# A change to a kernel

A Trainium2 kernel in raw Bass. Each change is traced through the code before it is run; then its result is given, and at the end why.

## The inputs

The reference program's inputs, by name, type and shape:

~~~text
x: float32 [8, 128, 256]
fside_S2_0: float32 [128]
ctx_2048: float32 [8, 128, 256]
mask_SxS2_bc0: bool [128, 128]
mask_BxS2_bk0: bool [8, 128]
L0_attn_Wq: float32 [256, 256]
L0_attn_Wk: float32 [256, 256]
L0_attn_Wv: float32 [256, 256]
L0_attn_Wo: float32 [256, 256]
L0_attn_bo: float32 [256]
L0_xattn_k: float32 [16, 256]
L0_ffn_shared_w1: float32 [2, 256, 176]
L0_ffn_shared_b1: float32 [2, 176]
L0_ffn_shared_w2: float32 [2, 176, 256]
L0_ffn_shared_b2: float32 [2, 256]
L0_ffn_routed_w1: float32 [16, 256, 176]
L0_ffn_routed_b1: float32 [16, 176]
L0_ffn_routed_w2: float32 [16, 176, 256]
L0_ffn_routed_b2: float32 [16, 256]
L0_ffn_centroids: float32 [16, 256]
L0_ffn_bias: float32 [16]
L1_attn_Wq: float32 [256, 256]
L1_attn_bq: float32 [256]
L1_attn_Wk: float32 [256, 256]
L1_attn_bk: float32 [256]
L1_attn_Wv: float32 [256, 256]
L1_attn_bv: float32 [256]
L1_attn_Wo: float32 [256, 256]
L1_attn_bo: float32 [256]
L1_xattn_Wq: float32 [256, 256]
L1_xattn_bq: float32 [256]
L1_xattn_Wk: float32 [64, 256]
L1_xattn_bk: float32 [64]
L1_xattn_Wv: float32 [64, 256]
L1_xattn_bv: float32 [64]
L1_xattn_Wo: float32 [256, 256]
L1_xattn_bo: float32 [256]
L1_ffn_router_w: float32 [32, 256]
L1_ffn_e_bias: float32 [32]
L1_ffn_W_gate: float32 [32, 256, 128]
L1_ffn_W_up: float32 [32, 256, 128]
L1_ffn_W_down: float32 [32, 128, 256]
L1_ffn_shared_gate: float32 [256, 256]
L1_ffn_shared_up: float32 [256, 256]
L1_ffn_shared_down: float32 [256, 256]
~~~

## The kernel

This version passes the check below. Parts that the changes do not touch are left out, as marked.

~~~python
from contextlib import ExitStack
import concourse.bass as bass
from concourse import mybir
from concourse.alu_op_type import AluOpType as ALU
ACT = mybir.ActivationFunctionType
AX = mybir.AxisListType
F32 = mybir.dt.float32
BF16 = mybir.dt.bfloat16
F16 = mybir.dt.float16
U8 = mybir.dt.uint8
U16 = mybir.dt.uint16
P = 128
B = 8
D = 256
DC = D // P
T = B * P
EPS = 1e-5
NEG = -1.0e30
FAR = -3.0e38
HF = 512
NH = T // HF
CH, CI = 16, 8
NS, NR, FF, KR = 2, 16, 176, 4
# ... lines 24 to 27 left out
GROUP = 32
E1, I1, NG1, TKG, K1 = 32, 128, 8, 3, 4
CAP = -(-5 * T // (4 * E1))
SLOTS = E1 * CAP
SC = SLOTS // P
SCALE1 = 2.5
ESPAN = [(0, 11), (11, 22), (22, 32)]
WRING = 16
NSMALL = 157 + NB0 + 2 * DC * 64
NMASK = B * P + P
def decoder_kernel(nc, A, out):
    ctx = ExitStack()
    with ctx:
        def sb(name, shape, dt=F32):
            return ctx.enter_context(nc.sbuf_tensor(name, shape, dt))
        sems = {}
        def S(name):
            if name not in sems:
                sems[name] = ctx.enter_context(nc.semaphore(name))
            return sems[name]
        X = sb("X", [P, B, D])
        xn = sb("xn", [P, B, D])
        xnT = sb("xnT", [P, DC, T])
        CT = sb("CT", [P, B, D])
        ctxT = sb("ctxT", [P, DC, T])
        wr0 = sb("wr0", [P, 2064])
        VX = sb("VX", [P, B, 64])
        WTs = [sb(f"WT{i}", [P, 4, DC, D]) for i in range(2)]
# ... lines 56 to 60 left out
        before = sb("before", [P, P], BF16)
# ... lines 62 to 85 left out
        EW = R1[:, 0:WRING * 3 * D].rearrange("p (e w) -> p e w", e=WRING)
        R2 = sb("R2", [P, 16384])
        def four_parts(t):
            return t.bitcast(F16).rearrange("p (s c t) -> p s c t", s=4, c=DC)
# ... lines 90 to 92 left out
        QS = R2[:, 4096:8192].bitcast(F16).rearrange("p (g t) -> p g t", g=8)
# ... lines 94 to 99 left out
        VC = VCz[:, 16:2064].rearrange("p (b h e) -> p b h e", b=B, h=8)
# ... lines 101 to 133 left out
        rs0 = R2[:, o + 1600:o + 1600 + B * 16].rearrange("p (b e) -> p b e", b=B)
        Pm = R2[:, 0:B * SLOTS // 2].bitcast(F16).rearrange("p (b s) -> p b s", b=B)
        PmT = R2[:, 5120:5120 + SC * T // 2].bitcast(F16).rearrange("p (k t) -> p k t", k=SC)
        Xp = R2[:, 10240:10240 + 2 * SLOTS].bitcast(F16).rearrange("p (n c s) -> p n c s", n=2, c=DC)
        yT = R2[:, 12800:12800 + 2 * SLOTS].rearrange("p (c s) -> p c s", c=DC)
        Y2 = R2[:, 0:SC * D].bitcast(F16).rearrange("p (n k d) -> p n k d", n=2, k=SC)
        w3 = R2[:, 15360:15360 + B * 48].bitcast(F16).rearrange("p (b e) -> p b e", b=B)
        slot_of = R2[:, 15744:15744 + SC * E1].rearrange("p (k e) -> p k e", k=SC)
        wslot = R2[:, 16064:16064 + SC]
        rs1 = wr0[:, 0:256].rearrange("p (b e) -> p b e", b=B)
        sb1 = wr0[:, 256:512].rearrange("p (b e) -> p b e", b=B)
        mk1 = wr0[:, 512:512 + B * 36].rearrange("p (b e) -> p b e", b=B)
# ... lines 146 to 154 left out
        VP = sb("VP", [P, 4096])
        VS = VP[:, :].rearrange("p (b h e) -> p b h e", b=B, h=16)
        Pb = VP[:, 0:2048].rearrange("p (a h k) -> p a h k", a=2, h=8)
        PT = VP[:, 2048:4096].rearrange("p (a k) -> p a k", a=4)
# ... lines 159 to 170 left out
        gact = ctxT[:, 0, :].rearrange("p (n t) -> p n t", n=2)
        uact = ctxT[:, 1, :].rearrange("p (n t) -> p n t", n=2)
        hs = CT[:, :, :].rearrange("p b d -> p (b d)").rearrange("p (c t) -> p c t", c=DC)
        esig = xnT[:, 0, 0:640].rearrange("p (n s) -> p n s", n=4)
        ef = xnT[:, 1, 0:640].rearrange("p (n s) -> p n s", n=4)
        eh = xnT[:, 0, 640:960].bitcast(F16).rearrange("p (n a s) -> p n a s", n=2, a=2)
        def two_experts(t):
            return t[:, 0:2 * 3 * D].bitcast(F16).rearrange("p (e a w) -> p e a w", e=2, a=2)
        EW16 = [two_experts(t_) for t_ in (
            xn[:, :, :].rearrange("p b d -> p (b d)"),
            WTs[0][:, :, :, :].rearrange("p a c d -> p (a c d)"),
            ctxT[:, :, :].rearrange("p c t -> p (c t)"),
            Pb[:, :, :, :].rearrange("p a h k -> p (a h k)"),
            wr0,
            PT[:, :, :].rearrange("p a k -> p (a k)"))]
        PS = ctx.enter_context(nc.psum_tensor("PS", [P, 8, 512], F32))
        def bank(i, n=512, parts=P):
            return PS[0:parts, i, 0:n]
        qk_scr = [nc.dram_tensor(f"qk_scr{i}", (4, D, T), F16, kind="Internal").ap() for i in range(3)]
        SELF0 = dict(n="a0", pair=pair0, LM=LMs, H=16, dv=16, upb=2, wt=0, sc=0.25, qb=0, vb=None, ob=0, KS=KSa)
        SELF1 = dict(n="a1", pair=pair1, LM=LMs, H=16, dv=16, upb=2, wt=1, sc=0.25, qb=1, vb=1, ob=2, KS=KSb)
        CROSS = dict(n="ax", LM=LMs, H=32, dv=8, upb=4, wt=0, sc=float(8.0 ** -0.5), qb=2, vb=3, ob=4, KS=KSx)
        ATTENTIONS = [SELF0, SELF1, CROSS]
        def past(c, event):
            total = 0
            for a in ATTENTIONS[:ATTENTIONS.index(c)]:
                units = a["upb"] * B
                total += {"qk_ps": 2 * 4, "qk_hi": 2 * 4, "qk": 2 * 4, "stacked": 16 * 12, "parked": 16 * 4,
                          "s": units, "st": units, "pv": units, "nT": units, "t1": units, "att": units,
                          "lm": 2 * units, "mx": 2 * units, "exp": 2 * units}.get(event, B)
            return total
        def unit_heads(c, u):
            if c is CROSS:
                gh, rp = divmod(u % 4, 2)
                return [(4 * (4 * gh + j) + 2 * rp + k, 32 * (2 * rp + k), 24, 4 * gh + j)
                        for k in range(2) for j in range(4)]
            return [(8 * (u % 2) + 2 * j + k, 64 * k, 48, 4 * (u % 2) + j) for k in range(2) for j in range(4)]
        def mask_of(c, b):
            return xmask[:, b, :] if c is CROSS else causal[:, :]
        def kv_head(c, h):
            return h // 4 if c["n"] == "ax" else h
        def turned(stage, b):
            if stage in (1, 4, 5):
                return PS[:, 5, 256:512]
            return bank((2 if stage == 3 and b < 4 else {0: 6, 2: 4, 3: 6}[stage]) + b % 2, 256)
        GE = 4
        NGR = E1 // GE
        GS = GE * CAP
        block = ctx.enter_context(nc.Block())
        @block.sync
        def _(sp):
            def load(dst, src, sem, **kw):
                sp.dma_start(dst, src, **kw).then_inc(S(sem), 16)
            for b in range(B):
                load(X[:, b, :], A["x"][:, b, :], f"x_loaded{b}")
            load(ctxT[:, :, :], A["ctxT"], "ctxT_loaded")
            def stack_rows(scr, to, parts, c, half, sem):
                dv = c["dv"]
                tiles = 4 if c is CROSS else 2
                pitch = P // tiles
                ts = slice(half * HF, (half + 1) * HF)
                for tile in range(tiles):
                    for term, part in enumerate(parts):
                        row = pitch * tile + dv * term
                        if to is KSx:
                            src = scr[part, 0:64, ts].rearrange("(g d) t -> d g t", g=8)
                        else:
                            src = scr[part, :, ts].rearrange("(g s d) t -> s d g t", g=8, s=tiles)[tile]
                        sp.dma_start(to[row:row + dv, :, ts], src).then_inc(S(sem), 16)
            def stack(c):
                scr = qk_scr[ATTENTIONS.index(c)]
                for half in range(NH):
                    ts = slice(half * HF, (half + 1) * HF)
                    sp.wait_ge(S("att_qk_hi"), past(c, "qk_hi") + 4 * (half + 1))
                    sp.wait_ge(S("att_qk"), past(c, "qk") + 4 * (half + 1))
                    for part in range(4):
                        sp.dma_start(scr[part, :, ts].rearrange("(c p) t -> p c t", p=P),
                                     c["pair"][:, part, :, ts]).then_inc(S(f"att_parked{half}"), 16)
                    sp.wait_ge(S(f"att_parked{half}"), past(c, "parked") + 64)
                    stack_rows(scr, QS, (0, 0, 1), c, half, f"att_stacked{half}")
                    stack_rows(scr, c["KS"], (2, 3, 2), c, half, f"att_stacked{half}")
# ... lines 252 to 255 left out
            load(WTs[1][:, :, :, :], A["wt_a1"], "w_a1")
            sp.wait_ge(S("att_st"), 2 * B)
            load(W1[:, :, :], A["w1"], "w_e0")
            load(W2[:, :, :], A["w2"], "w_e0")
            load(b2cat[:, :], A["b2"], "b_e0")
            load(m8[:, :], A["masks"], "b_ax")
            sp.wait_ge(S("kx_lo"), NH)
            for part in range(2):
                sp.dma_start(qk_scr[2][2 + part, 0:64, :], kx[:, part, :]).then_inc(S("kx_parked"), 16)
            sp.wait_ge(S("att_proj"), B)
            load(WTs[0][:, :, :, :], A["wt_ax"], "w_ax")
            stack(SELF1)
            sp.wait_ge(S("w16_hi"), 2 * NH * NB0)
            sp.wait_ge(S("w16_lo"), 2 * NH * NB0)
            sp.wait_ge(S("kx_parked"), 32)
            for half in range(NH):
                stack_rows(qk_scr[2], KSx, (2, 3, 2), CROSS, half, f"kx_stacked{half}")
            def expert(e):
                sl = e % WRING
                load(EW[:, sl, :], A["experts"][:, e, :], f"ew{sl // GE}")
            for e in range(10):
                expert(e)
            for half in range(NH):
                ts = slice(half * HF, (half + 1) * HF)
                sp.wait_ge(S("qx_hi"), 2 * (half + 1))
                sp.wait_ge(S("qx_lo"), 2 * (half + 1))
                for part in range(2):
                    sp.dma_start(qk_scr[2][part, :, ts].rearrange("(c p) t -> p c t", p=P),
                                 qx[:, part, :, ts]).then_inc(S(f"qx_parked{half}"), 16)
                sp.wait_ge(S(f"qx_parked{half}"), 32)
                sp.wait_ge(S("att_st"), past(CROSS, "st") - B * (1 - half))
                stack_rows(qk_scr[2], QS, (0, 0, 1), CROSS, half, f"qx_stacked{half}")
            sp.wait_ge(S("att_proj"), 2 * B)
            load(WTs[1][:, :, :, :], A["wt_s1"], "w_s1")
            sp.wait_ge(S("att_st"), past(CROSS, "st") + 4 * B)
            for e in range(10, E1):
                if e >= WRING and e % GE == 0:
                    sp.wait_ge(S("cwA_lo"), (e - WRING) // GE + 1)
                    sp.wait_ge(S("cwB_lo"), (e - WRING) // GE + 1)
                expert(e)
            for b in range(B):
                sp.wait_ge(S("x_updated"), 5 * B + b + 1)
                sp.dma_start(out[:, b, :], X[:, b, :]).then_inc(S("stored"), 16)
            sp.wait_ge(S("stored"), 16 * B)
        @block.gpsimd
        def _(pool):
            chain = [0]
            def link(ins):
                chain[0] += 1
                ins.then_inc(S("pool_chain"), 1)
                pool.wait_ge(S("pool_chain"), chain[0])
            g = nc.gpsimd
            link(g.memset(mhalf[:, :], -0.5))
            def rstd_of(stage, b, n=1):
                pool.wait_ge(S("var_ready"), stage * B + b + n)
                link(g.tensor_scalar(veps[:, b:b + n], mv[:, b:b + n, 1], EPS, None, ALU.add))
                g.tensor_tensor(rstd[:, b:b + n], veps[:, b:b + n], mhalf[:, :].broadcast_to([P, n]),
                                ALU.pow).then_inc(S("rstd"), n)
            def band(t, v, lo, hi, pattern, mult=1, fill0=1.0):
                link(g.memset(v, 1.0))
                link(g.affine_select(out=v, in_=v, compare_op=ALU.is_ge, fill=0.0, base=lo,
                                     pattern=pattern, channel_multiplier=mult))
                return g.affine_select(out=v, in_=v, compare_op=ALU.is_ge, fill=0.0, base=hi,
                                       pattern=[[-s, n] for s, n in pattern], channel_multiplier=-mult)
# ... lines 320 to 322 left out
            def add_row(c, stage, b):
                pool.wait_ge(S("rows"), 16)
                pool.wait_ge(S("ln_done"), stage * B + b + 1)
                g.tensor_tensor(X[:, b, :], X[:, b, :], bbc[:, c["ob"], :], ALU.add).then_inc(S("x_biased"), 1)
            def spreads(c, stage, then=None):
                upb = c["upb"]
                U = upb * B
# ... lines 330 to 390 left out
            def flat(b):
                pool.wait_ge(S("ln_done"), 2 * B + b + 1)
                g.tensor_tensor(X[:, b, :], X[:, b, :], xn[:, b, :], ALU.add).then_inc(S("x_flat"), 1)
# ... lines 394 to 402 left out
            for i in range(NH * NB0):
                blk = i % NB0
                m = P if blk < NB0 - 1 else LAST0
                pool.wait_ge(S("w16_hi"), 2 * i + 2)
                g.tensor_tensor(w1s[:, i % 4, 1, :, 0:m], W1[:, :, blk * P:blk * P + m], w1s[:, i % 4, 0, :, 0:m],
                                ALU.subtract).then_inc(S("w16_lo"), 1)
                g.tensor_tensor(w2s[0:m, i % 4, 1, :], W2[0:m, blk, :], w2s[0:m, i % 4, 0, :],
                                ALU.subtract).then_inc(S("w16_lo"), 1)
                if i == NB0 + 2:
                    rstd_of(3, 0, 4)
# ... lines 413 to 416 left out
            spreads(CROSS, 4)
            pool.wait_ge(S("att_proj"), 3 * B)
            band(slot_of, slot_of, 0, CAP - 1, [[P, SC], [-CAP, E1]]).then_inc(S("slot_of"), 1)
            for b in range(B):
                pool.wait_ge(S("xs_hi"), b + 1)
                g.tensor_tensor(xs[1][:, b, :], xn[:, b, :], xs[0][:, b, :], ALU.subtract).then_inc(S("xs_lo"), 1)
            for j in range(NH * DC):
                half, ic = divmod(j, DC)
                pool.wait_ge(S("s_up"), j + 1)
                g.tensor_tensor(hs[:, ic, half * HF:(half + 1) * HF], gact[:, j % 2, :], uact[:, j % 2, :],
                                ALU.mult).then_inc(S("hs"), 1)
            for gr in range(NGR):
                pool.wait_ge(S("cwB_hi"), gr + 1)
                w = EW16[2 * (gr % 3) + 1]
                e = GE * gr % WRING + 2
                g.tensor_tensor(w[:, :, 1, :], EW[:, e:e + 2, :], w[:, :, 0, :], ALU.subtract).then_inc(S("cwB_lo"), 1)
        @block.scalar
        def _(act):
            s = nc.scalar
            chain = [0]
            def link(ins):
                chain[0] += 1
                ins.then_inc(S("act_chain"), 1)
                act.wait_ge(S("act_chain"), chain[0])
            def xnt(stage, b):
                act.wait_ge(S("xnT_ps"), stage * B + b + 1)
                s.activation(xnT[:, :, b * P:(b + 1) * P], turned(stage, b).rearrange("p (c t) -> p c t", c=DC),
                             ACT.Copy).then_inc(S("xnT_ready"), 1)
            def prepare(c, stage):
                act.wait_ge(S("small"), 16)
                i = 0
                for half in range(NH):
                    for b in range(4 * half, 4 * half + 4):
                        xnt(stage, b)
                    for w in range(2):
                        for cc in range(DC):
                            i += 1
                            act.wait_ge(S("att_qk_ps"), past(c, "qk_ps") + i)
                            s.activation(c["pair"][:, 2 * w, cc, half * HF:(half + 1) * HF], bank(2 * w + cc), ACT.Identity,
                                         bias=bcol[:, c["qb"], 2 * w + cc:2 * w + cc + 1]).then_inc(S("att_qk_hi"), 1)
            def cross_keys():
                for half in range(NH):
                    act.wait_ge(S("kx_ps"), half + 1)
                    s.activation(kx[:, 0, half * HF:(half + 1) * HF], bank(6 + half, parts=64), ACT.Identity,
                                 bias=bcol[0:64, 2, 2:3]).then_inc(S("kx_hi"), 1)
            def cross_queries(half):
                for cc in range(DC):
                    act.wait_ge(S("qx_ps"), DC * half + cc + 1)
                    s.activation(qx[:, 0, cc, half * HF:(half + 1) * HF], bank(2 * half + cc), ACT.Identity,
                                 bias=bcol[:, 2, cc:cc + 1]).then_inc(S("qx_hi"), 1)
            def attention(c, stage):
                n, H, dv, upb = c["n"], c["H"], c["dv"], c["upb"]
                cross = n == "ax"
                U = upb * B
# ... lines 471 to 524 left out
            def block_high(i):
                blk = i % NB0
                m = P if blk < NB0 - 1 else LAST0
                if i >= 4:
                    act.wait_ge(S("down0"), i - 3)
                s.activation(w1s[:, i % 4, 0, :, 0:m], W1[:, :, blk * P:blk * P + m], ACT.Copy).then_inc(S("w16_hi"), 1)
                s.activation(w2s[0:m, i % 4, 0, :], W2[0:m, blk, :], ACT.Copy).then_inc(S("w16_hi"), 1)
# ... lines 532 to 547 left out
            act.wait_ge(S("score1_ps"), 1)
            s.activation(rs1, bank(2, B * E1).rearrange("p (b e) -> p b e", b=B), ACT.Sigmoid).then_inc(S("score1"), 1)
            for b in range(B):
                s.activation(xs[0][:, b, :], xn[:, b, :], ACT.Copy).then_inc(S("xs_hi"), 1)
            def shared(j):
                act.wait_ge(S("s_ps"), j + 1)
                if j >= 2:
                    act.wait_ge(S("hs"), j - 1)
                s.activation(gact[:, j % 2, :], bank(4 + 2 * (j % 2)), ACT.Silu).then_inc(S("s_gate"), 1)
                s.activation(uact[:, j % 2, :], bank(5 + 2 * (j % 2)), ACT.Copy).then_inc(S("s_up"), 1)
            def high_parts(gr):
                act.wait_ge(S(f"ew{gr % 4}"), 16 * GE * (gr // 4 + 1))
                if gr == 0:
                    act.wait_ge(S("xs_lo"), B)
                elif gr == 1:
                    act.wait_ge(S("hs"), NH * DC)
                elif gr == 2:
                    act.wait_ge(S("wslot"), 2)
                else:
                    act.wait_ge(S("y_ps"), gr - 2)
                e = GE * gr % WRING
                s.activation(EW16[2 * (gr % 3)][:, :, 0, :], EW[:, e:e + 2, :], ACT.Copy).then_inc(S("cwA_hi"), 1)
            for j in range(NH * DC):
                shared(j)
            high_parts(0)
            high_parts(1)
            act.wait_ge(S("gather_ps"), 1)
            for k, (e0, e1) in enumerate(ESPAN):
                for dc in range(DC):
                    s.activation(Xp[:, 0, dc, e0 * CAP:e1 * CAP], bank(2 * k + dc, (e1 - e0) * CAP),
                                 ACT.Copy).then_inc(S("Xp_hi"), 1)
            for gr in range(NGR):
                act.wait_ge(S("eup_ps"), gr + 1)
                s.activation(esig[:, gr % 4, :], bank(gr % 2, GS), ACT.Silu).then_inc(S("esig"), 1)
                for k in ([gr] if gr < NGR - 1 else range(gr, SC)):
                    act.wait_ge(S("PmT_ps"), k + 1)
                    s.activation(PmT[:, k, :], PS[:, 6 + k % 2, :].bitcast(F16), ACT.Copy).then_inc(S("PmT"), 1)
                if gr + 2 < NGR:
                    high_parts(gr + 2)
            for k in range(SC):
                act.wait_ge(S("Y_ps"), k + 1)
                s.activation(Y2[:, 0, k, :], bank(4 + k % 4, D), ACT.Copy,
                             scale=wslot[:, k:k + 1]).then_inc(S("y_hi"), 1)
        @block.vector
        def _(dve):
            v = nc.vector
            chain = [0]
            def link(ins):
                chain[0] += 1
                ins.then_inc(S("dve_chain"), 1)
                dve.wait_ge(S("dve_chain"), chain[0])
            def variance(b):
                link(v.bn_stats(stats[:, b, :], X[:, b, :]))
                v.bn_aggr(mv[:, b, :], stats[:, b, :]).then_inc(S("var_ready"), 1)
            def add_to_x(b, src):
                x = X[:, b, :]
                v.tensor_tensor(x, x, src, ALU.add).then_inc(S("x_updated"), 1)
            def update(b, stage, src):
                add_to_x(b, src)
                if stage < 5:
                    dve.wait_ge(S("x_updated"), stage * B + b + 1)
                    variance(b)
            def normalise(stage, b):
                dve.wait_ge(S("rstd"), stage * B + b + 1)
                v.tensor_scalar(xn[:, b, :], X[:, b, :], mv[:, b, 0:1], rstd[:, b:b + 1], ALU.subtract,
                                ALU.mult).then_inc(S("ln_done"), 1)
# ... lines 614 to 648 left out
            def cross_keys():
                for half in range(NH):
                    ts = slice(half * HF, (half + 1) * HF)
                    dve.wait_ge(S("kx_hi"), half + 1)
                    v.scalar_tensor_tensor(kx[:, 1, ts], bank(6 + half, parts=64), bcol[0:64, 2, 2:3], kx[:, 0, ts],
                                           ALU.add, ALU.subtract).then_inc(S("kx_lo"), 1)
                dve.wait_ge(S("vx_ps"), 1)
                v.tensor_tensor(VX[:, :, :], bank(3).rearrange("p (b e) -> p b e", b=B),
                                bbc[:, 3, 0:64].unsqueeze(1).broadcast_to([P, B, 64]), ALU.add).then_inc(S("vx"), 1)
            def cross_values():
                link(v.memset(VCz, 0.0))
                v.memset(VC[:, :, :, 8:16], 1.0).then_inc(S("vc"), 1)
                dve.wait_ge(S("vx"), 1)
                v.tensor_copy(VC[:, :, :, 0:8], VX[:, :, :].rearrange("p b (h e) -> p b h e", h=8)).then_inc(S("vc"), 1)
                dve.wait_ge(S("b_ax"), 16)
                link(v.tensor_tensor(xmask[:, :, :], mk8[:, :, :],
                                     mq8[:, :].unsqueeze(1).broadcast_to([P, B, P]), ALU.max))
                v.tensor_scalar(xmask[:, :, :], xmask[:, :, :], NEG, None, ALU.mult).then_inc(S("xmask"), 1)
            def cross_queries(half):
                for cc in range(DC):
                    dve.wait_ge(S("qx_hi"), DC * half + cc + 1)
                    v.scalar_tensor_tensor(qx[:, 1, cc, half * HF:(half + 1) * HF], bank(2 * half + cc),
                                           bcol[:, 2, cc:cc + 1], qx[:, 0, cc, half * HF:(half + 1) * HF],
                                           ALU.add, ALU.subtract).then_inc(S("qx_lo"), 1)
            def attention(c, stage):
                n, H, dv, upb = c["n"], c["H"], c["dv"], c["upb"]
                cross = n == "ax"
                U = upb * B
# ... lines 677 to 726 left out
            def skipped(b):
                dve.wait_ge(S("skip_ps"), b + 1)
                v.tensor_tensor(wb[:, b, :], CT[:, b, :], bank(4 + b % 2, 256), ALU.mult).then_inc(S("wb_ready"), 1)
# ... lines 730 to 852 left out
            for part in range(3):
                link(v.tensor_copy(w3[:, :, part * E1:(part + 1) * E1], gt1))
                if part < 2:
                    link(v.tensor_tensor(gt1, gt1, w3[:, :, part * E1:(part + 1) * E1], ALU.subtract))
            v.memset(su1, 0.0).then_inc(S("w3"), 1)
            def split_weights(gr):
                dve.wait_ge(S(f"ew{gr % 4}"), 16 * GE * (gr // 4 + 1))
                if gr >= 3:
                    dve.wait_ge(S("y_ps"), gr - 2)
                e = GE * gr % WRING
                v.tensor_copy(EW16[2 * (gr % 3) + 1][:, :, 0, :], EW[:, e + 2:e + 4, :]).then_inc(S("cwB_hi"), 1)
                w = EW16[2 * (gr % 3)]
                dve.wait_ge(S("cwA_hi"), gr + 1)
                v.tensor_tensor(w[:, :, 1, :], EW[:, e:e + 2, :], w[:, :, 0, :], ALU.subtract).then_inc(S("cwA_lo"), 1)
            split_weights(0)
            split_weights(1)
            dve.wait_ge(S("gather_ps"), 1)
            for k, (e0, e1) in enumerate(ESPAN):
                for dc in range(DC):
                    dve.wait_ge(S("Xp_hi"), DC * k + dc + 1)
                    v.tensor_tensor(Xp[:, 1, dc, e0 * CAP:e1 * CAP], bank(2 * k + dc, (e1 - e0) * CAP),
                                    Xp[:, 0, dc, e0 * CAP:e1 * CAP], ALU.subtract).then_inc(S("Xp_lo"), 1)
            dve.wait_ge(S("slot_of"), 1)
            for hb in range(2):
                dve.wait_ge(S("wslot_ps"), hb + 1)
# ... lines 878 to 881 left out
                link(ins)
                v.tensor_reduce(wslot[:, 5 * hb:5 * hb + 5], wprod, AX.XY, ALU.add).then_inc(S("wslot"), 1)
                dve.wait_ge(S("wslot"), hb + 1)
            for gr in range(NGR):
                dve.wait_ge(S("esig"), gr + 1)
                link(v.tensor_tensor(ef[:, gr % 4, :], esig[:, gr % 4, :], PS[:, gr % 2, 256:256 + GS], ALU.mult))
                link(v.tensor_copy(eh[:, gr % 2, 0, :], ef[:, gr % 4, :]))
                v.tensor_tensor(eh[:, gr % 2, 1, :], ef[:, gr % 4, :], eh[:, gr % 2, 0, :],
                                ALU.subtract).then_inc(S("eh"), 1)
                if gr >= 1:
                    k = gr - 1
                    dve.wait_ge(S("y_ps"), k + 1)
                    v.tensor_copy(yT[:, :, k * GS:(k + 1) * GS], PS[:, 2 + k % 2, 0:2 * GS].rearrange("p (c s) -> p c s", c=DC)).then_inc(S("yT"), 1)
                if gr + 2 < NGR:
                    split_weights(gr + 2)
            k = NGR - 1
            dve.wait_ge(S("y_ps"), k + 1)
            v.tensor_copy(yT[:, :, k * GS:(k + 1) * GS], PS[:, 2 + k % 2, 0:2 * GS].rearrange("p (c s) -> p c s", c=DC)).then_inc(S("yT"), 1)
            for k in range(SC):
                dve.wait_ge(S("y_hi"), k + 1)
                v.scalar_tensor_tensor(Y2[:, 1, k, :], bank(4 + k % 4, D), wslot[:, k:k + 1],
                                       Y2[:, 0, k, :], ALU.mult, ALU.subtract).then_inc(S("y_lo"), 1)
            for b in range(B):
                dve.wait_ge(S("e1_out"), b + 1)
                update(b, 5, bank(b % 4, 256))
        @block.tensor
        def _(pe):
            PRODUCTS = ((0, 0), (0, 1), (1, 0))
            def mm(o_, l, r, start, stop):
                return nc.tensor.matmul(o_, l, r, start=start, stop=stop)
            def tr(o_, i_):
                k = i_.shape[0]
                return nc.tensor.transpose(o_, i_, ident[0:k, 0:k])
            def keep_busy(n, i=7):
                w = ident[:, :].bitcast(BF16)
                for _ in range(n):
                    mm(bank(i, 256), w[:, 0:P], w, True, True)
            def xnt(stage, b):
                i = stage * B + b
                pe.wait_ge(S("ln_done"), i + 1)
                if b >= 2:
                    pe.wait_ge(S("xnT_ready"), i - 1)
                for cc in range(DC):
                    ins = tr(turned(stage, b)[:, cc * P:(cc + 1) * P], xn[:, b, cc * P:(cc + 1) * P])
                ins.then_inc(S("xnT_ps"), 1)
            def prepare(c, stage):
                WT = WTs[c["wt"]]
# ... lines 929 to 957 left out
            def cross_keys():
                pe.wait_ge(S("x_updated"), 2 * B)
                for half in range(NH):
                    for dc in range(DC):
                        ins = mm(bank(6 + half, parts=64), wkv[:, 0, dc, :], ctxT[:, dc, half * HF:(half + 1) * HF], dc == 0, dc == 1)
                    ins.then_inc(S("kx_ps"), 1)
                for b in range(B):
                    for dc in range(DC):
                        ins = mm(PS[:, 3, b * 64:(b + 1) * 64], ctxT[:, dc, b * P:(b + 1) * P], wkv[:, 1, dc, :], dc == 0, dc == 1)
                ins.then_inc(S("vx_ps"), 1)
            def cross_queries(half):
                pe.wait_ge(S("w_ax"), 16)
                pe.wait_ge(S("xnT_ready"), 4 * B + 4 * (half + 1))
                for cc in range(DC):
                    for dc in range(DC):
                        ins = mm(bank(2 * half + cc), WTs[0][:, 0, dc, cc * P:(cc + 1) * P],
                                 xnT[:, dc, half * HF:(half + 1) * HF], dc == 0, dc == 1)
                    ins.then_inc(S("qx_ps"), 1)
            def attention(c, stage):
                n, H, dv, upb = c["n"], c["H"], c["dv"], c["upb"]
                cross = n == "ax"
                WT = WTs[c["wt"]]
# ... lines 980 to 993 left out
                def scores(u):
                    ts = slice(u // upb * P, (u // upb + 1) * P)
                    for j in range(4):
                        for k in range(2):
                            _, row, rows, idx = unit_heads(c, u)[4 * k + j]
                            ins = mm(PS[:, k, j * P:(j + 1) * P], QS[row:row + rows, idx, ts],
                                     c["KS"][row:row + rows, idx, ts], False, j == 3)
                    ins.then_inc(S("att_s"), 1)
                def less_max(u):
                    for k in range(2):
                        i = 2 * u + k
                        pe.wait_ge(S("att_lm"), past(c, "lm") + i + 1)
                        if i >= 3:
                            pe.wait_ge(S("att_exp"), past(c, "exp") + i - 2)
                        for j in range(4):
                            mm(PS[:, 2 + i % 3, j * P:(j + 1) * P],
                               c["LM"][:, u % 3, 4 * k + j, :], negidb[:, :], j == 0, False)
                def scores_by_key(u):
                    ts = slice(u // upb * P, (u // upb + 1) * P)
                    for j in range(4):
                        for k in range(2):
                            _, row, rows, idx = unit_heads(c, u)[4 * k + j]
                            ins = mm(PS[:, 2 + (2 * u + k) % 3, j * P:(j + 1) * P], c["KS"][row:row + rows, idx, ts],
                                     QS[row:row + rows, idx, ts], False, j == 3)
                    ins.then_inc(S("att_st"), 1)
# ... lines 1019 to 1032 left out
                U = upb * B
# ... lines 1034 to 1188 left out
            WT = WTs[1]
# ... lines 1190 to 1216 left out
            ins.then_inc(S("gather_ps"), 1)
            pe.wait_ge(S("w3"), 1)
            for k in range(SC):
                for b in range(B):
                    ins = mm(PS[:, 6 + k // 5, k % 5 * 96:(k % 5 + 1) * 96], Pm[:, b, k * P:(k + 1) * P], w3[:, b, :],
                             b == 0, b == B - 1)
                if k % 5 == 4:
                    ins.then_inc(S("wslot_ps"), 1)
            def turn_onehots(k):
                if k < 2:
                    pe.wait_ge(S("wslot"), k + 1)
                else:
                    pe.wait_ge(S("PmT"), k - 1)
                o_ = PS[:, 6 + k % 2, :].bitcast(F16)
                for b in range(B):
                    ins = nc.tensor.transpose(o_[:, b * P:(b + 1) * P], Pm[:, b, k * P:(k + 1) * P], identh[:, :])
                ins.then_inc(S("PmT_ps"), 1)
            def expert_up(gr):
                pe.wait_ge(S("cwA_lo"), gr + 1)
                pe.wait_ge(S("cwB_lo"), gr + 1)
                if gr >= 2:
                    pe.wait_ge(S("eh"), gr - 1)
                for q in range(GE):
                    e = GE * gr + q
                    W = EW16[2 * (gr % 3) + q // 2][:, q % 2]
                    for w in range(2):
                        for dc in range(DC):
                            for pw, px in PRODUCTS:
                                ins = mm(PS[:, gr % 2, 256 * w + q * CAP:256 * w + (q + 1) * CAP],
                                         W[:, pw, w * D + dc * P:w * D + (dc + 1) * P],
                                         Xp[:, px, dc, e * CAP:(e + 1) * CAP], dc == 0 and pw + px == 0, dc == 1 and pw == 1)
                ins.then_inc(S("eup_ps"), 1)
            def expert_down(gr):
                pe.wait_ge(S("eh"), gr + 1)
                if gr >= 2:
                    pe.wait_ge(S("yT"), gr - 1)
                for q in range(GE):
                    W = EW16[2 * (gr % 3) + q // 2][:, q % 2]
                    for dc in range(DC):
                        for pw, ph in PRODUCTS:
                            ins = mm(PS[:, 2 + gr % 2, dc * GS + q * CAP:dc * GS + (q + 1) * CAP],
                                     W[:, pw, 2 * D + dc * P:2 * D + (dc + 1) * P],
                                     eh[:, gr % 2, ph, q * CAP:(q + 1) * CAP], pw + ph == 0, pw == 1)
                ins.then_inc(S("y_ps"), 1)
            pe.wait_ge(S("Xp_hi"), 2 * len(ESPAN))
            pe.wait_ge(S("Xp_lo"), 2 * len(ESPAN))
            expert_up(0)
            for gr in range(NGR):
                if gr + 1 < NGR:
                    expert_up(gr + 1)
                for k in ([gr] if gr < NGR - 1 else range(gr, SC)):
                    turn_onehots(k)
                expert_down(gr)
            pe.wait_ge(S("yT"), NGR)
            pe.wait_ge(S("PmT"), SC)
            for k in range(SC):
                if k >= 4:
                    pe.wait_ge(S("y_lo"), k - 3)
                for dc in range(DC):
                    ins = tr(PS[:, 4 + k % 4, dc * P:(dc + 1) * P], yT[:, dc, k * P:(k + 1) * P])
                ins.then_inc(S("Y_ps"), 1)
            pe.wait_ge(S("hs"), NH * DC)
            for b in range(B):
                if b >= 4:
# ... lines 1281 to 1284 left out
                for k in range(SC):
                    for part in range(2):
                        if b == 0:
                            pe.wait_ge(S(("y_hi", "y_lo")[part]), k + 1)
                        ins = mm(o_, PmT[:, k, b * P:(b + 1) * P], Y2[:, part, k, :], False, k == SC - 1 and part == 1)
                ins.then_inc(S("e1_out"), 1)
def lay_out(a):
    import numpy as np
    def wt(*ws):
        t = np.zeros((P, len(ws), DC, D), np.float32)
        for k, w in enumerate(ws):
            t[:, k, :, 0:w.shape[0]] = w.T.reshape(DC, P, w.shape[0]).transpose(1, 0, 2)
        return t
    def by_rows(w):
        return w.T.reshape(DC, P, -1).transpose(1, 0, 2)
    def attn(n):
        return wt(a[f"{n}_Wq"], a[f"{n}_Wk"], a[f"{n}_Wv"], a[f"{n}_Wo"])
# ... lines 1302 to 1336 left out
        ctxT=a["ctx_2048"].reshape(T, DC, P).transpose(2, 1, 0),
# ... lines 1338 to 1346 left out
def kernel(**inputs):
# ... lines 1348 to 1353 left out
    for name, a in lay_out({k: _np.asarray(v) for k, v in inputs.items()}).items():
        a = _np.ascontiguousarray(a)
        arrays[f"in_{name}_dram"] = a
        args[name] = nc.dram_tensor(f"in_{name}_dram", a.shape, _mybir.dt.from_np(a.dtype), kind="ExternalInput").ap()
    out = nc.dram_tensor("out_0_dram", (P, B, D), _mybir.dt.float32, kind="ExternalOutput").ap()
# ... lines 1359 to 1362 left out
~~~

## The check

Each version is built for the chip and then run in the instruction-level simulator with its race detector on. The run must end, and the outputs must be finite and agree with the reference within bounds. A version can fail by a data race, a semaphore race, a deadlock, NaN or inf, wrong values, a read of memory that it has not written, or a refusal by the build. The simulator fills memory that was never written with NaN and refuses most reads of bytes that still belong to an earlier tile.

## Change 1, to the kernel above

~~~diff
--- before.py
+++ after.py
@@ -134,12 +134,12 @@
         rs0 = R2[:, o + 1600:o + 1600 + B * 16].rearrange("p (b e) -> p b e", b=B)
         Pm = R2[:, 0:B * SLOTS // 2].bitcast(F16).rearrange("p (b s) -> p b s", b=B)
         PmT = R2[:, 5120:5120 + SC * T // 2].bitcast(F16).rearrange("p (k t) -> p k t", k=SC)
-        Xp = R2[:, 10240:10240 + 2 * SLOTS].bitcast(F16).rearrange("p (n c s) -> p n c s", n=2, c=DC)
-        yT = R2[:, 12800:12800 + 2 * SLOTS].rearrange("p (c s) -> p c s", c=DC)
+        Xp = R2[:, 10240:10240 + DC * (SLOTS + 24)].rearrange("p (c s) -> p c s", c=DC)
+        Yd = R2[:, 12848:12848 + SC * D].rearrange("p (k d) -> p k d", k=SC)
         Y2 = R2[:, 0:SC * D].bitcast(F16).rearrange("p (n k d) -> p n k d", n=2, k=SC)
-        w3 = R2[:, 15360:15360 + B * 48].bitcast(F16).rearrange("p (b e) -> p b e", b=B)
-        slot_of = R2[:, 15744:15744 + SC * E1].rearrange("p (k e) -> p k e", k=SC)
-        wslot = R2[:, 16064:16064 + SC]
+        w3 = R2[:, 15408:15408 + B * 48].bitcast(F16).rearrange("p (b e) -> p b e", b=B)
+        slot_of = R2[:, 15792:15792 + SC * E1].rearrange("p (k e) -> p k e", k=SC)
+        wslot = R2[:, 16112:16112 + SC]
         rs1 = wr0[:, 0:256].rearrange("p (b e) -> p b e", b=B)
         sb1 = wr0[:, 256:512].rearrange("p (b e) -> p b e", b=B)
         mk1 = wr0[:, 512:512 + B * 36].rearrange("p (b e) -> p b e", b=B)
@@ -171,18 +171,10 @@
         gact = ctxT[:, 0, :].rearrange("p (n t) -> p n t", n=2)
         uact = ctxT[:, 1, :].rearrange("p (n t) -> p n t", n=2)
         hs = CT[:, :, :].rearrange("p b d -> p (b d)").rearrange("p (c t) -> p c t", c=DC)
-        esig = xnT[:, 0, 0:640].rearrange("p (n s) -> p n s", n=4)
-        ef = xnT[:, 1, 0:640].rearrange("p (n s) -> p n s", n=4)
-        eh = xnT[:, 0, 640:960].bitcast(F16).rearrange("p (n a s) -> p n a s", n=2, a=2)
-        def two_experts(t):
-            return t[:, 0:2 * 3 * D].bitcast(F16).rearrange("p (e a w) -> p e a w", e=2, a=2)
-        EW16 = [two_experts(t_) for t_ in (
-            xn[:, :, :].rearrange("p b d -> p (b d)"),
-            WTs[0][:, :, :, :].rearrange("p a c d -> p (a c d)"),
-            ctxT[:, :, :].rearrange("p c t -> p (c t)"),
-            Pb[:, :, :, :].rearrange("p a h k -> p (a h k)"),
-            wr0,
-            PT[:, :, :].rearrange("p a k -> p (a k)"))]
+        esig = xnT[:, 0, 0:512].rearrange("p (n a i) -> p n a i", n=2, a=2)
+        eh = xnT[:, 0, 512:1024].rearrange("p (n a i) -> p n a i", n=2, a=2)
+        ehT = xnT[:, 1, 0:512].rearrange("p (n a s) -> p n a s", n=2, a=2)
+        Yp = WTs[0][:, :, :, :].rearrange("p a c d -> p (a c d)").rearrange("p (n a d) -> p n a d", n=4, a=2)
         PS = ctx.enter_context(nc.psum_tensor("PS", [P, 8, 512], F32))
         def bank(i, n=512, parts=P):
             return PS[0:parts, i, 0:n]
@@ -213,7 +205,12 @@
             if stage in (1, 4, 5):
                 return PS[:, 5, 256:512]
             return bank((2 if stage == 3 and b < 4 else {0: 6, 2: 4, 3: 6}[stage]) + b % 2, 256)
+        PIECES = [(e, r, 128 * k, min(CAP - r, 128 * (k + 1) - CAP * e - r), k)
+                  for e in range(E1) for k in range(SC) for r in [max(0, 128 * k - CAP * e)]
+                  if r < CAP and 128 * (k + 1) > CAP * e]
         GE = 4
+        def pieces(gr):
+            return 16 * sum(p_[0] // GE == gr for p_ in PIECES)
         NGR = E1 // GE
         GS = GE * CAP
         block = ctx.enter_context(nc.Block())
@@ -270,6 +267,13 @@
             sp.wait_ge(S("kx_parked"), 32)
             for half in range(NH):
                 stack_rows(qk_scr[2], KSx, (2, 3, 2), CROSS, half, f"kx_stacked{half}")
+            def dense_rows(gr):
+                sp.wait_ge(S("yp"), gr + 1)
+                for e, r, first, n, k in PIECES:
+                    if e // GE == gr:
+                        row = CAP * e + r - first
+                        sp.dma_start(Yd[row:row + n, k, :],
+                                     Yp[64 * (e % 2) + r:64 * (e % 2) + r + n, gr % 4, e % GE // 2, :]).then_inc(S(f"yd{gr}"), 16)
             def expert(e):
                 sl = e % WRING
                 load(EW[:, sl, :], A["experts"][:, e, :], f"ew{sl // GE}")
@@ -290,9 +294,13 @@
             sp.wait_ge(S("att_st"), past(CROSS, "st") + 4 * B)
             for e in range(10, E1):
                 if e >= WRING and e % GE == 0:
-                    sp.wait_ge(S("cwA_lo"), (e - WRING) // GE + 1)
-                    sp.wait_ge(S("cwB_lo"), (e - WRING) // GE + 1)
+                    gr = (e - WRING) // GE
+                    sp.wait_ge(S("y_ps"), gr + 1)
                 expert(e)
+                if e >= WRING and e % GE == GE - 1:
+                    dense_rows((e - WRING) // GE)
+            for gr in range((E1 - WRING) // GE, NGR):
+                dense_rows(gr)
             for b in range(B):
                 sp.wait_ge(S("x_updated"), 5 * B + b + 1)
                 sp.dma_start(out[:, b, :], X[:, b, :]).then_inc(S("stored"), 16)
@@ -425,11 +433,6 @@
                 pool.wait_ge(S("s_up"), j + 1)
                 g.tensor_tensor(hs[:, ic, half * HF:(half + 1) * HF], gact[:, j % 2, :], uact[:, j % 2, :],
                                 ALU.mult).then_inc(S("hs"), 1)
-            for gr in range(NGR):
-                pool.wait_ge(S("cwB_hi"), gr + 1)
-                w = EW16[2 * (gr % 3) + 1]
-                e = GE * gr % WRING + 2
-                g.tensor_tensor(w[:, :, 1, :], EW[:, e:e + 2, :], w[:, :, 0, :], ALU.subtract).then_inc(S("cwB_lo"), 1)
         @block.scalar
         def _(act):
             s = nc.scalar
@@ -555,38 +558,30 @@
                     act.wait_ge(S("hs"), j - 1)
                 s.activation(gact[:, j % 2, :], bank(4 + 2 * (j % 2)), ACT.Silu).then_inc(S("s_gate"), 1)
                 s.activation(uact[:, j % 2, :], bank(5 + 2 * (j % 2)), ACT.Copy).then_inc(S("s_up"), 1)
-            def high_parts(gr):
-                act.wait_ge(S(f"ew{gr % 4}"), 16 * GE * (gr // 4 + 1))
-                if gr == 0:
-                    act.wait_ge(S("xs_lo"), B)
-                elif gr == 1:
-                    act.wait_ge(S("hs"), NH * DC)
-                elif gr == 2:
-                    act.wait_ge(S("wslot"), 2)
-                else:
-                    act.wait_ge(S("y_ps"), gr - 2)
-                e = GE * gr % WRING
-                s.activation(EW16[2 * (gr % 3)][:, :, 0, :], EW[:, e:e + 2, :], ACT.Copy).then_inc(S("cwA_hi"), 1)
             for j in range(NH * DC):
                 shared(j)
-            high_parts(0)
-            high_parts(1)
             act.wait_ge(S("gather_ps"), 1)
             for k, (e0, e1) in enumerate(ESPAN):
-                for dc in range(DC):
-                    s.activation(Xp[:, 0, dc, e0 * CAP:e1 * CAP], bank(2 * k + dc, (e1 - e0) * CAP),
-                                 ACT.Copy).then_inc(S("Xp_hi"), 1)
+                s.activation(Xp[:, 0, e0 * CAP:e1 * CAP], bank(2 * k, (e1 - e0) * CAP), ACT.Copy).then_inc(S("Xp0"), 1)
+            def onehots(k):
+                act.wait_ge(S("PmT_ps"), k + 1)
+                s.activation(PmT[:, k, :], PS[:, 6 + k % 2, :].bitcast(F16), ACT.Copy).then_inc(S("PmT"), 1)
             for gr in range(NGR):
                 act.wait_ge(S("eup_ps"), gr + 1)
-                s.activation(esig[:, gr % 4, :], bank(gr % 2, GS), ACT.Silu).then_inc(S("esig"), 1)
-                for k in ([gr] if gr < NGR - 1 else range(gr, SC)):
-                    act.wait_ge(S("PmT_ps"), k + 1)
-                    s.activation(PmT[:, k, :], PS[:, 6 + k % 2, :].bitcast(F16), ACT.Copy).then_inc(S("PmT"), 1)
-                if gr + 2 < NGR:
-                    high_parts(gr + 2)
+                if gr >= 2:
+                    act.wait_ge(S("eh"), gr - 1)
+                s.activation(esig[:, gr % 2], bank(gr % 2).rearrange("p (a w) -> p a w", a=2)[:, :, 0:I1],
+                             ACT.Silu).then_inc(S("esig"), 1)
+                onehots(gr)
+                act.wait_ge(S("ehT_ps"), gr + 1)
+                s.activation(ehT[:, gr % 2], bank(2 + gr % 2, 256).rearrange("p (a s) -> p a s", a=2),
+                             ACT.Copy).then_inc(S("ehT"), 1)
+            for k in range(NGR, SC):
+                onehots(k)
             for k in range(SC):
-                act.wait_ge(S("Y_ps"), k + 1)
-                s.activation(Y2[:, 0, k, :], bank(4 + k % 4, D), ACT.Copy,
+                for gr in sorted({p_[0] // GE for p_ in PIECES if p_[4] == k}):
+                    act.wait_ge(S(f"yd{gr}"), pieces(gr))
+                s.activation(Y2[:, 0, k, :], Yd[:, k, :], ACT.Copy,
                              scale=wslot[:, k:k + 1]).then_inc(S("y_hi"), 1)
         @block.vector
         def _(dve):
@@ -855,23 +850,10 @@
                 if part < 2:
                     link(v.tensor_tensor(gt1, gt1, w3[:, :, part * E1:(part + 1) * E1], ALU.subtract))
             v.memset(su1, 0.0).then_inc(S("w3"), 1)
-            def split_weights(gr):
-                dve.wait_ge(S(f"ew{gr % 4}"), 16 * GE * (gr // 4 + 1))
-                if gr >= 3:
-                    dve.wait_ge(S("y_ps"), gr - 2)
-                e = GE * gr % WRING
-                v.tensor_copy(EW16[2 * (gr % 3) + 1][:, :, 0, :], EW[:, e + 2:e + 4, :]).then_inc(S("cwB_hi"), 1)
-                w = EW16[2 * (gr % 3)]
-                dve.wait_ge(S("cwA_hi"), gr + 1)
-                v.tensor_tensor(w[:, :, 1, :], EW[:, e:e + 2, :], w[:, :, 0, :], ALU.subtract).then_inc(S("cwA_lo"), 1)
-            split_weights(0)
-            split_weights(1)
+            link(v.memset(Xp[:, :, SLOTS:SLOTS + 24], 0.0))
             dve.wait_ge(S("gather_ps"), 1)
             for k, (e0, e1) in enumerate(ESPAN):
-                for dc in range(DC):
-                    dve.wait_ge(S("Xp_hi"), DC * k + dc + 1)
-                    v.tensor_tensor(Xp[:, 1, dc, e0 * CAP:e1 * CAP], bank(2 * k + dc, (e1 - e0) * CAP),
-                                    Xp[:, 0, dc, e0 * CAP:e1 * CAP], ALU.subtract).then_inc(S("Xp_lo"), 1)
+                v.tensor_copy(Xp[:, 1, e0 * CAP:e1 * CAP], bank(2 * k + 1, (e1 - e0) * CAP)).then_inc(S("Xp1"), 1)
             dve.wait_ge(S("slot_of"), 1)
             for hb in range(2):
                 dve.wait_ge(S("wslot_ps"), hb + 1)
@@ -882,24 +864,23 @@
                 link(ins)
                 v.tensor_reduce(wslot[:, 5 * hb:5 * hb + 5], wprod, AX.XY, ALU.add).then_inc(S("wslot"), 1)
                 dve.wait_ge(S("wslot"), hb + 1)
+            def rows_of(gr):
+                dve.wait_ge(S("y_ps"), gr + 1)
+                if gr >= 4:
+                    dve.wait_ge(S(f"yd{gr - 4}"), pieces(gr - 4))
+                v.tensor_copy(Yp[:, gr % 4], bank(4 + gr % 2).rearrange("p (a d) -> p a d", a=2)).then_inc(S("yp"), 1)
             for gr in range(NGR):
                 dve.wait_ge(S("esig"), gr + 1)
-                link(v.tensor_tensor(ef[:, gr % 4, :], esig[:, gr % 4, :], PS[:, gr % 2, 256:256 + GS], ALU.mult))
-                link(v.tensor_copy(eh[:, gr % 2, 0, :], ef[:, gr % 4, :]))
-                v.tensor_tensor(eh[:, gr % 2, 1, :], ef[:, gr % 4, :], eh[:, gr % 2, 0, :],
-                                ALU.subtract).then_inc(S("eh"), 1)
+                if gr >= 2:
+                    dve.wait_ge(S("ehT_ps"), gr - 1)
+                v.tensor_tensor(eh[:, gr % 2], esig[:, gr % 2],
+                                bank(gr % 2).rearrange("p (a w) -> p a w", a=2)[:, :, I1:2 * I1], ALU.mult).then_inc(S("eh"), 1)
                 if gr >= 1:
-                    k = gr - 1
-                    dve.wait_ge(S("y_ps"), k + 1)
-                    v.tensor_copy(yT[:, :, k * GS:(k + 1) * GS], PS[:, 2 + k % 2, 0:2 * GS].rearrange("p (c s) -> p c s", c=DC)).then_inc(S("yT"), 1)
-                if gr + 2 < NGR:
-                    split_weights(gr + 2)
-            k = NGR - 1
-            dve.wait_ge(S("y_ps"), k + 1)
-            v.tensor_copy(yT[:, :, k * GS:(k + 1) * GS], PS[:, 2 + k % 2, 0:2 * GS].rearrange("p (c s) -> p c s", c=DC)).then_inc(S("yT"), 1)
+                    rows_of(gr - 1)
+            rows_of(NGR - 1)
             for k in range(SC):
                 dve.wait_ge(S("y_hi"), k + 1)
-                v.scalar_tensor_tensor(Y2[:, 1, k, :], bank(4 + k % 4, D), wslot[:, k:k + 1],
+                v.scalar_tensor_tensor(Y2[:, 1, k, :], Yd[:, k, :], wslot[:, k:k + 1],
                                        Y2[:, 0, k, :], ALU.mult, ALU.subtract).then_inc(S("y_lo"), 1)
             for b in range(B):
                 dve.wait_ge(S("e1_out"), b + 1)
@@ -1232,49 +1213,47 @@
                     ins = nc.tensor.transpose(o_[:, b * P:(b + 1) * P], Pm[:, b, k * P:(k + 1) * P], identh[:, :])
                 ins.then_inc(S("PmT_ps"), 1)
             def expert_up(gr):
-                pe.wait_ge(S("cwA_lo"), gr + 1)
-                pe.wait_ge(S("cwB_lo"), gr + 1)
+                pe.wait_ge(S(f"ew{gr % 4}"), 16 * GE * (gr // 4 + 1))
                 if gr >= 2:
                     pe.wait_ge(S("eh"), gr - 1)
-                for q in range(GE):
-                    e = GE * gr + q
-                    W = EW16[2 * (gr % 3) + q // 2][:, q % 2]
-                    for w in range(2):
-                        for dc in range(DC):
-                            for pw, px in PRODUCTS:
-                                ins = mm(PS[:, gr % 2, 256 * w + q * CAP:256 * w + (q + 1) * CAP],
-                                         W[:, pw, w * D + dc * P:w * D + (dc + 1) * P],
-                                         Xp[:, px, dc, e * CAP:(e + 1) * CAP], dc == 0 and pw + px == 0, dc == 1 and pw == 1)
+                for a in range(2):
+                    for dc in range(DC):
+                        for c in range(2):
+                            e = GE * gr + 2 * a + c
+                            w = EW[:, e % WRING, 0:2 * D].rearrange("p (w c i) -> p w c i", w=2, c=DC)[:, :, dc, :]
+                            ins = mm(PS[64 * c:64 * c + 64, gr % 2, a * 256:(a + 1) * 256], Xp[:, dc, e * CAP:e * CAP + 64],
+                                     w, dc == 0, dc == 1)
                 ins.then_inc(S("eup_ps"), 1)
-            def expert_down(gr):
+            def turn_hidden(gr):
                 pe.wait_ge(S("eh"), gr + 1)
                 if gr >= 2:
-                    pe.wait_ge(S("yT"), gr - 1)
-                for q in range(GE):
-                    W = EW16[2 * (gr % 3) + q // 2][:, q % 2]
-                    for dc in range(DC):
-                        for pw, ph in PRODUCTS:
-                            ins = mm(PS[:, 2 + gr % 2, dc * GS + q * CAP:dc * GS + (q + 1) * CAP],
-                                     W[:, pw, 2 * D + dc * P:2 * D + (dc + 1) * P],
-                                     eh[:, gr % 2, ph, q * CAP:(q + 1) * CAP], pw + ph == 0, pw == 1)
+                    pe.wait_ge(S("ehT"), gr - 1)
+                for a in range(2):
+                    ins = tr(PS[:, 2 + gr % 2, a * P:(a + 1) * P], eh[:, gr % 2, a, :])
+                ins.then_inc(S("ehT_ps"), 1)
+            def expert_down(gr):
+                pe.wait_ge(S("ehT"), gr + 1)
+                if gr >= 2:
+                    pe.wait_ge(S("yp"), gr - 1)
+                for a in range(2):
+                    for c in range(2):
+                        e = GE * gr + 2 * a + c
+                        ins = mm(PS[64 * c:64 * c + 64, 4 + gr % 2, a * D:(a + 1) * D], ehT[:, gr % 2, a, 64 * c:64 * c + 64],
+                                 EW[:, e % WRING, 2 * D:3 * D], True, True)
                 ins.then_inc(S("y_ps"), 1)
-            pe.wait_ge(S("Xp_hi"), 2 * len(ESPAN))
-            pe.wait_ge(S("Xp_lo"), 2 * len(ESPAN))
+            pe.wait_ge(S("Xp0"), len(ESPAN))
+            pe.wait_ge(S("Xp1"), len(ESPAN))
             expert_up(0)
             for gr in range(NGR):
                 if gr + 1 < NGR:
                     expert_up(gr + 1)
-                for k in ([gr] if gr < NGR - 1 else range(gr, SC)):
-                    turn_onehots(k)
+                turn_hidden(gr)
+                turn_onehots(gr)
                 expert_down(gr)
-            pe.wait_ge(S("yT"), NGR)
+            for k in range(NGR, SC):
+                turn_onehots(k)
+            pe.wait_ge(S("yp"), NGR)
             pe.wait_ge(S("PmT"), SC)
-            for k in range(SC):
-                if k >= 4:
-                    pe.wait_ge(S("y_lo"), k - 3)
-                for dc in range(DC):
-                    ins = tr(PS[:, 4 + k % 4, dc * P:(dc + 1) * P], yT[:, dc, k * P:(k + 1) * P])
-                ins.then_inc(S("Y_ps"), 1)
             pe.wait_ge(S("hs"), NH * DC)
             for b in range(B):
                 if b >= 4:
~~~

### Trace

1. Hunks in order.
 - R2 views: `Xp` becomes fp32 with 24 padding columns per half. `Yd` replaces `yT`. `w3`, `slot_of` and `wslot` shift by 48 words.
 - xnT views: `esig`, `eh` and `ehT` replace `esig`, `ef` and `eh`. `Yp` lies in `WTs[0]`, and `EW16` goes.
 - `PIECES` and `pieces` are added.
 - sp: `dense_rows` DMAs use `yp` and `yd{gr}`; the expert reload waits on `y_ps`.
 - pool: the weight-split loop goes.
 - act: `high_parts` goes; there are `Xp0`, a 2-slot `esig`, `onehots` and `ehT`, and `Y2` is read from `Yd`.
 - dve: `split_weights` goes; there are a pad memset, `Xp1`, `rows_of`, and `eh` as one product.
 - pe: fp32 up into banks 0/1, `turn_hidden` into 2/3, down into 4/5; the final `yT` transposes go.

2. R2 arithmetic. CAP = ceil(5120/128) = 40, SLOTS = 1280, SC = 10. Xp spans 10240 to 10240+2·1304 = 12848; Yd 12848 to 15408; w3 384 words to 15792; slot_of 320 to 16112; wslot to 16122, below 16384. PmT ends at 10240 and Pm at 5120. No two printed views live together overlap. Other R2 views are defined in omitted lines, so older tenants of words 16074 to 16121 cannot be checked.

3. Does any expert read past Xp? e = 31 reads columns 1240 to 1303, the last of the 1304. The 24 pad columns come from `link(v.memset(Xp[:, :, SLOTS:SLOTS + 24], 0.0))`, which finishes before `Xp1` can reach 3. The rest come from `Xp0` and `Xp1` copies, each waited to 3. The 24 extra columns for other experts are the neighbour's tokens, hence finite. The memset itself now runs before `gather_ps`, on words 11520–11543 and 12824–12847. A gather input such as `xs` living there would be disturbed; its definition is omitted, so the question stays open but small.

4. Up matmul shapes. Stationary [128, 64], moving `(w c i)` with c = dc, giving gate 128 and up 128 columns; the old offsets `w * D + dc * P` are the same bytes. Output is 64 partitions at 0 or 64, 256 fp32 columns at 0 or 256, within one 2 KiB bank. fp32 stationary and moving agree in dtype.

5. Could a start clear a partial sum? For a = 0 the order is dc0 c0, dc0 c1, dc1 c0, dc1 c1. The Trainium skill's PSUM page says `first_mm` clears bits for the whole bank in the written 32-partition quadrants. c = 0 and c = 1 write different quadrants, so neither clears the other. The a = 1 starts come after both a = 0 groups end, and data is kept. Down uses `True, True`, so nothing is pending.

6. EW reuse. `expert_up(0)` waits ew0 ≥ 64; gr = 4 waits 128. Slots 0–3 are reloaded only after `y_ps` ≥ 1, posted by the last down matmul of group 0, after its up matmuls; the TensorE page states that matmuls complete in program order. So no reload overtakes a reader, and no second-round increment can meet the 64 wait. Act, dve and pool no longer read EW.

7. Hidden path, slots of two.
 - gr = 0: esig(0) from bank 0, then eh(0) after `esig` ≥ 1, transpose into bank 2 after `eh` ≥ 1, ehT(0), down into bank 4 after `ehT` ≥ 1.
 - gr = 2: `expert_up(2)` waits eh ≥ 1, so both readers of bank 0 are done. Act waits eh ≥ 1 before esig slot 0. Dve waits `ehT_ps` ≥ 1 before eh slot 0. `turn_hidden(2)` waits ehT ≥ 1 for bank 2.
 - Act overwriting ehT slot 0 waits `ehT_ps` ≥ 3; down(0) precedes that transpose on PE and matmuls complete in order. Down(2) waits yp ≥ 1 for bank 4.
 - gr = 7 follows with 6, 6, 6 and yp ≥ 6.
 Act and dve touch one bank only in sequence through `esig`, so no bank conflict appears.

8. First use of the banks: gather results sit in banks 0–5, and `expert_up(0)` waits all three of `Xp0` and of `Xp1`. Banks 6/7 keep the `wslot` gates in `turn_onehots`.

9. Down and rows. `ehT` columns 64c to 64c+63 are expert 4gr+2a+c; EW words 512–767 are W2 with the hidden index on partitions. `rows_of` copies [128, 2, 256]; all 128 partitions were written by c = 0 and 1. Yp needs 4·2·256 = 2048 words, exactly WTs[0]. Its cross-attention weights precede this by PE program order; the shared expert uses `WTs[1]`.

10. `PIECES` by hand. e = 0: (r 0, n 40, k 0). e = 3: k 0 gives r 0, n = min(40, 8) = 8, row 120; k 1 gives r 8, n 32, row 0. e = 15: k 4, n 40, row 88; k 5 has r = 40 and is dropped. e = 16: k 5, row 0. e = 31: k 9, row 1240−1152 = 88, n 40. Every dense row is covered once. Source partition 64(e%2)+r and index e%4//2 match down.

11. DMA counts. Each `yd{gr}` is waited only at its full `pieces(gr)`, so the shared-semaphore hazard of partial counts does not arise. `rows_of(4)` waits yd0 before rewriting Yp slot 0. Act waits every group touching tile k; k = 1 covers slots 128–255, groups 0 and 1. Dve reads Yd after `y_hi`, which follows act's wait.

12. Does a cycle exist? sp: y_ps 1, four loads, yp 1, rows of group 0, y_ps 2, and so on. PE reaches `expert_up(4)` in trip 3, needing ew0 128, loaded after y_ps 1. Its later demands are met because yp 1 comes in dve trip 1. `rows_of(7)` needs yd3, issued after y_ps 4 and yp 4. Dve trip gr needs only y_ps gr, and PE trip gr needs eh gr+1, whose predecessor is down(gr−2) or earlier. Trailing one-hots 8 and 9 match on PE and act. No cycle.

13. Removed waits. Act lost `wslot` ≥ 2 yet reads `wslot` as scale: `onehots(1)` waits `PmT_ps` ≥ 2, and PE's `turn_onehots(1)` waits `wslot` ≥ 2. Y2 over Pm: act passed `PmT_ps` ≥ 10, so Pm's transposes are done, and the earlier w3 matmuls too. The final PE writes to banks 0–3 follow eh 8 and ehT 8. The old wr0 guard goes with its write.

14. esig(0) and esig(1) can now write xnT words 0–511 before the `wslot` work. `wprod` is defined in omitted lines; the dropped `wslot` ≥ 2 wait guarded wr0, which suggests that it lived there. xnT's shared-expert readers came before on PE.

15. No fault is found. The riskiest new access is act's read of `Yd` filled by scattered DMAs, closed by `act.wait_ge(S(f"yd{gr}"), pieces(gr))`. Residual doubt is the early pad memset and the shifted R2 words against unseen tenants. The forecast is a pass.

Verdict before the run: it passes the check (chance of passing: 80 in 100).

### Result

The version passed the check. It also gave the right result on a Trainium2 chip.

## Why change 1 passed

A near version failed with a semaphore race:

~~~text
SemaphoreRace: DVE (I-4023) waits for semaphore $146 yd2 >= 32, which can be met by SP (I-254) (incremented it to 16), SP (I-255) (incremented it to 32) and also by SP (I-262) (incremented it to 48), SP (I-263) (incremented it to 64): on hardware the wait may pass after either.
~~~

From that version to this one:

~~~diff
--- before.py
+++ after.py
@@ -210,4 +210,6 @@
                   if r < CAP and 128 * (k + 1) > CAP * e]
         GE = 4
+        def pieces(gr):
+            return 16 * sum(p_[0] // GE == gr for p_ in PIECES)
         NGR = E1 // GE
         GS = GE * CAP
@@ -272,5 +274,5 @@
                         row = CAP * e + r - first
                         sp.dma_start(Yd[row:row + n, k, :],
-                                     Yp[64 * (e % 2) + r:64 * (e % 2) + r + n, gr % 4, e % GE // 2, :]).then_inc(S(f"yd{k}"), 16)
+                                     Yp[64 * (e % 2) + r:64 * (e % 2) + r + n, gr % 4, e % GE // 2, :]).then_inc(S(f"yd{gr}"), 16)
             def expert(e):
                 sl = e % WRING
@@ -295,8 +297,8 @@
                     gr = (e - WRING) // GE
                     sp.wait_ge(S("y_ps"), gr + 1)
-                    if gr:
-                        dense_rows(gr - 1)
                 expert(e)
-            for gr in range((E1 - WRING) // GE - 1, NGR):
+                if e >= WRING and e % GE == GE - 1:
+                    dense_rows((e - WRING) // GE)
+            for gr in range((E1 - WRING) // GE, NGR):
                 dense_rows(gr)
             for b in range(B):
@@ -578,5 +580,6 @@
                 onehots(k)
             for k in range(SC):
-                act.wait_ge(S(f"yd{k}"), 16 * sum(p_[4] == k for p_ in PIECES))
+                for gr in sorted({p_[0] // GE for p_ in PIECES if p_[4] == k}):
+                    act.wait_ge(S(f"yd{gr}"), pieces(gr))
                 s.activation(Y2[:, 0, k, :], Yd[:, k, :], ACT.Copy,
                              scale=wslot[:, k:k + 1]).then_inc(S("y_hi"), 1)
@@ -865,6 +868,5 @@
                 dve.wait_ge(S("y_ps"), gr + 1)
                 if gr >= 4:
-                    for k in sorted({p_[4] for p_ in PIECES if p_[0] // GE == gr - 4}):
-                        dve.wait_ge(S(f"yd{k}"), 16 * sum(p_[4] == k and p_[0] // GE <= gr - 4 for p_ in PIECES))
+                    dve.wait_ge(S(f"yd{gr - 4}"), pieces(gr - 4))
                 v.tensor_copy(Yp[:, gr % 4], bank(4 + gr % 2).rearrange("p (a d) -> p a d", a=2)).then_inc(S("yp"), 1)
             for gr in range(NGR):
~~~

The delicate place is the reuse of `Yp` slots. `rows_of(5)` rewrites slot 1, from which sp's DMAs read group 1's rows. It is held by `dve.wait_ge(S(f"yd{gr - 4}"), pieces(gr - 4))`, because `yd{gr}` is incremented only by that group's DMAs. Group 1 has five pieces (e4, e5, e6 split in two, e7), so the wait is for 80, its full count.

The near version counted by dense tile, `yd{k}`. Tile 2 holds slots 256 to 383: pieces of e6 and e7 (group 1), then e8 and e9 (group 2). Before `rows_of(5)`, dve waited for `yd2` at 32 of 64. `dense_rows(2)` follows sp's waits for `y_ps` 4 and `yp` 3, neither of which waits for group 1's DMAs, so its DMAs can be in flight too. That fits the message: 16 and 32 likely come from e6 and e7, 48 and 64 from e8 and e9. By the message, group 2's increments could meet dve's wait in place of group 1's.

The rule comes from the message, and the Trainium skill's DMA page agrees: two DMAs in flight sharing one semaphore can satisfy an intermediate wait early. Act's wait was already for a tile's full count; it now waits for every group that feeds the tile.

The trace in hindsight. Step 11 decided it: every `yd{gr}` is waited "only at its full `pieces(gr)`", the very property the near version lacked. Step 10's pieces recount correctly.

Step 7: "touch one bank only in sequence through `esig`" is false. Bank 4 passes from act to dve through `Xp0` and PE, bank 3 from dve to act through `Xp1`.

Step 12: "Dve trip gr needs only y_ps gr" is false. It also needs `esig` gr+1, `ehT_ps` gr−1 from trip 2, and `yd{gr-5}` from trip 5. That eh gr+1 has as predecessor "down(gr−2) or earlier" is false too: eh(gr) follows esig(gr), which needs `expert_up(gr)` and, through act's trip gr−1, `turn_hidden(gr-1)` and `turn_onehots(gr-1)`, all later on PE than down(gr−2). All of them still precede PE trip gr, so no cycle follows.

Step 14: "esig(0) and esig(1) can now write xnT words 0–511 before the `wslot` work" is false. `esig(1)` follows `ehT_ps` 1, hence eh(0), which dve issues after `wslot` 2; only words 0–255 can be early.

Steps 2, 3, 9 and 14 rested partly on left-out lines; the pass found no fault there.

To carry over. When several DMAs increment one semaphore and a wait asks for less than their total, check whether a later DMA's increment is ordered after neither that wait nor the increments that it counts; one semaphore for each use of the buffer slot being freed, as `yd{gr}` is, makes the wait a full count.
